# A change to a kernel

A Trainium2 kernel in raw Bass. Each change is traced through the code before it is run; then its result is given, and at the end why.

## The inputs

From the reference program:

~~~python
kernel_name = 'mk_adaln_d2_jaxref_r8_ca90e5'
~~~

The reference program's inputs, by name, type and shape:

~~~text
L0_attn_hidden_states: float32 [8, 256, 128]
L0_attn_Wq: float32 [128, 128]
L0_attn_bq: float32 [128]
L0_attn_Wv: float32 [128, 128]
L0_attn_bv: float32 [128]
L0_attn_anomaly_matrix: float32 [128, 128]
L0_ffn_router_w: float32 [128, 8]
L0_ffn_router_b: float32 [8]
L0_ffn_sw1: float32 [128, 256]
L0_ffn_sb1: float32 [256]
L0_ffn_sw2: float32 [256, 128]
L0_ffn_sb2: float32 [128]
L0_ffn_rw1: float32 [8, 128, 256]
L0_ffn_rb1: float32 [8, 256]
L0_ffn_rw2: float32 [8, 256, 128]
L0_ffn_rb2: float32 [8, 128]
L0_c: float32 [8, 128]
L0_wmod: float32 [128, 768]
L1_attn_Wq: float32 [128, 128]
L1_attn_bq: float32 [128]
L1_attn_Wk: float32 [128, 128]
L1_attn_bk: float32 [128]
L1_attn_Wv: float32 [128, 128]
L1_attn_bv: float32 [128]
L1_attn_temperature: float32 [16, 1, 1]
L1_ffn_gate_w: float32 [8, 128]
L1_ffn_w_gate: float32 [8, 128, 176]
L1_ffn_w_up: float32 [8, 128, 176]
L1_ffn_w_down: float32 [8, 176, 128]
L1_ffn_sw_gate: float32 [128, 176]
L1_ffn_sw_up: float32 [128, 176]
L1_ffn_sw_down: float32 [176, 128]
L1_ffn_shared_gate_w: float32 [1, 128]
L1_c: float32 [8, 128]
L1_wmod: float32 [128, 768]
~~~

## The kernel

This version passes the check below. Parts that the changes do not touch are left out, as marked.

~~~python
from contextlib import ExitStack
import concourse.bass as bass
from concourse import mybir
D = 128
B, S = 8, 256
TOK = B * S
NT = TOK // D
TPB = S // D
NP = B // 2
TPP = NT // NP
PT = TOK // NP
E = 8
H0 = 256
C0 = H0 // D
H1 = 176
F1 = (E + 1) * H1
C1 = -(-F1 // D)
FP = C1 * D
HEADS, DH = 16, 8
HPG = 4
NG = B * HEADS // HPG
GPB = HEADS // HPG
GPP = NG // NP
GT = HPG * DH * 2
KVR = 4
LAG = 4
GR = 4
STEPS0 = (E + 1) * C0
EPS = 1e-5
def two_block_adaln(nc, a, out, scratch):
    fp32, fp32r = mybir.dt.float32, mybir.dt.float32r
    bf16, u32 = mybir.dt.bfloat16, mybir.dt.uint32
    ACT, ALU, AX = mybir.ActivationFunctionType, mybir.AluOpType, mybir.AxisListType
    with ExitStack() as ctx:
        def sb(name, shape, dt=fp32):
            return ctx.enter_context(nc.sbuf_tensor(name, shape, dt))
        def sem(name):
            return ctx.enter_context(nc.semaphore(name))
        X = sb("X", [128, NT, D])
        SC = sb("SC", [128, NT, D])
        AO = SC
        XT = sb("XT", [128, TOK])
        XH = sb("XH", [128, 2, PT], fp32r)
        XL = sb("XL", [128, 2, PT], fp32r)
        qT = sb("qT", [128, TOK])
        with ExitStack() as early:
            def sb_early(name, shape, dt=fp32):
                return early.enter_context(nc.sbuf_tensor(name, shape, dt))
            PR = sb_early("PR", [128, NT, S])
            PRT = sb_early("PRT", [128, B, TPB, S])
            tqT = sb_early("tqT", [128, TOK])
            V = sb_early("V", [128, NT, D])
            w0q = sb_early("w0q", [128, D]); w0v = sb_early("w0v", [128, D]); w0a = sb_early("w0a", [128, D])
            b0v = sb_early("b0v", [128, D])
            mrow0 = sb_early("mrow0", [128, B, D])
        EX = sb("EX", [128, 3, HPG, 2 * S])
        VS = sb("VS", [128, 2, GPP, S], fp32r)
        KS = sb("KS", [128, 2, GPP, S], fp32r)
        HH = tqT
        ident = sb("ident", [128, 128])
        ones = sb("ones", [128, 128])
        iota = sb("iota", [128, E])
        yT = sb("yT", [128, 2, PT])
        tmp = sb("tmp", [128, 4, PT])
        hidf = tmp[:, 2:4, :]
        hidf0 = tmp
        with ExitStack() as first:
            stage0 = first.enter_context(nc.sbuf_tensor("stage0", [128, 2 * STEPS0 * D], fp32))
        with ExitStack() as between:
            EX3 = between.enter_context(nc.sbuf_tensor("EX3", [128, HPG, 2 * S], fp32))
        hidh = sb("hidh", [128, 3, PT], fp32r)
        hidl = sb("hidl", [128, 3, PT], fp32r)
        O = sb("O", [128, 2, GPB, S])
        def ex1(g, j):
            return EX[:, g % 4, j, :] if g % 4 < 3 else EX3[:, j, :]
        stage1 = tmp[:, :, :].rearrange("p r n -> p (r n)")[:, 0:FP]
        b0q = sb("b0q", [128, 1])
        rw0 = sb("rw0", [128, E]); rb0 = sb("rb0", [128, E])
        ub0 = sb("ub0", [128, E + 1, C0]); sb2 = sb("sb2", [128, 1])
        db0 = sb("db0", [128, D])
        w1q = sb("w1q", [128, D]); w1vk = sb("w1vk", [128, 2 * D]); b1q = sb("b1q", [128, 1])
        b1v = sb("b1v", [128, D]); b1kt = sb("b1kt", [128, 2, D])
        temp = sb("temp", [128, 2])
        rw1 = sb("rw1", [128, E + 1])
        WH = sb("WH", [128, 3 * FP], fp32r)
        WL = sb("WL", [128, 3 * FP], fp32r)
        wmod = sb("wmod", [128, 2, 6 * D])
        act_out = wmod[:, :, :].rearrange("p l n -> p (l n)").rearrange("p (r n) -> p r n", r=3)
        cT = sb("cT", [128, 2, B]); scT = sb("scT", [128, 2, B])
        G = sb("G", [128, GR, PT])
        mrow1 = sb("mrow1", [128, B, D])
        mcol = sb("mcol", [128, 2, 6, B])
        gtmc = sb("gtmc", [128, 2, B])
        st = sb("st", [128, NT, 6]); mv = sb("mv", [128, 4, NT, 2])
        ve = sb("ve", [128, 4, NT]); rstd = sb("rstd", [128, 4, NT])
        mhalf = sb("mhalf", [128, NT]); phalf = sb("phalf", [128, NT])
        dg = tmp[:, 0:4:3, :].rearrange("p r (t d) -> p r t d", d=D); ss = sb("ss", [128, NT]); nrm = sb("nrm", [128, NT])
        rn = sb("rn", [128, NT])
        nm0 = sb("nm0", [128, NT]); warm = sb("warm", [128, 1]); gr = sb("gr", [B, 2 * D]); grt = sb("grt", [B, 2 * D]); Z0 = sb("Z0", [128, NT])
        nz = sb("nz", [128, NT])
        ctmp = tmp[:, 1, :].rearrange("p (r t d) -> p r t d", r=2, d=D)
        RP = 2 * TPP
        lg = sb("lg", [128, RP, E + 1]); ld = sb("ld", [128, RP, E + 1]); ex = sb("ex", [128, RP, E + 1])
        nmr = sb("nmr", [128, RP]); top = sb("top", [128, RP, 8]); tix = sb("tix", [128, RP, 8], u32)
        tif = sb("tif", [128, RP, 2]); tden = sb("tden", [128, RP]); trc = sb("trc", [128, RP])
        tw = sb("tw", [128, RP, 2]); oh = sb("oh", [128, RP, 2, E])
        W = sb("W", [128, RP, E + 1]); res = sb("res", [128, RP, E + 1])
        WT = sb("WT", [128, 2, PT])
# ... lines 109 to 114 left out
        P = ctx.enter_context(nc.psum_tensor("P", [128, 8, PT], fp32))
        names = ["ld_c", "ld_i", "ld_mod0", "ld_mod1", "ld_b", "ld_w0", "ld_v0", "ld_up0", "ld_down0", "ld_w1", "ld_r1", "silu_done",
# ... lines 117 to 120 left out
                 "s0_ps", "nm0_ready", "p0_ready", "pt_ps", "pt_sb", "c0_ps", "c0_read", "x0_ready",
                 "w0_high", "w0_low", "zeroed", "stage_loaded", "w1_high", "w1_low",
                 "xh_ready", "xl_ready", "r_ps", "rd_ready", "rex_ready", "w_ready", "wt_ps", "wt_sb",
                 "up_ps", "act_ready", "bc_read", "high_ready", "low_ready", "down_done",
                 "y_sb", "z_ps", "z_read", "g_ps", "u_ps", "gact_ready", "u_read",
                 "q1_ps", "q1_sb", "kv_ps",
                 "kvs_ready", "s1_ps", "nm1_ready", "e1_ready", "rz_ready", "qs_ready", "c1_ps",
# ... lines 128 to 141 left out
        def per_partition(v, n):
            return v.rearrange("(p n) -> p n", n=n)
        def tiles(p):
            return range(TPP * p, TPP * p + TPP)
        def half(p):
            return slice(TPP * (p % 2), TPP * (p % 2) + TPP)
        def summed(n):
            return min(n, NP) * STEPS0 + max(n - NP, 0) * C1
        def cols(p):
            return slice(PT * p, PT * p + PT)
        def block0(i):
            return (i + E * C0) % STEPS0
        def experts_of(n):
            i = n % C1
            rows = range(i * D, i * D + D)
            return sorted({min(r // H1, E) for r in rows})
        def gate_loads(q):
            return 1 if q < NP * E else len(experts_of(q - NP * E))
        def gates_loaded(q):
            return 16 * sum(gate_loads(m) for m in range(q % GR, q + 1, GR))
        def gates_used(q):
            return C0 * (q + 1) if q < NP * E else NP * E * C0 + q - NP * E + 1
        N_LD = {"ld_c": 3, "ld_i": 1, "ld_mod0": 1, "ld_mod1": 1, "ld_b": 7, "ld_w0": 3, "ld_v0": 2, "ld_up0": 2, "ld_down0": 2, "ld_w1": 6, "ld_r1": 2}
        @block.sync
        def _(sp):
            def load(dst, src, name):
                sp.dma_start(dst, src).then_inc(s[name], 16)
            def load_x(p):
                sp.dma_start(X[:, TPP * p:TPP * p + TPP, :],
                             a["x"].rearrange("(t p) d -> p t d", p=128)[:, TPP * p:TPP * p + TPP, :]
                             ).then_inc(ld_x[p], 16)
# ... lines 173 to 187 left out
            ups = stage0[:, 0:STEPS0 * D].rearrange("p (e h) -> p e h", e=E + 1)
            downs = stage0[:, STEPS0 * D:].rearrange("p (e c d) -> p e c d", e=E + 1, c=C0)
            load(ups[:, 0:E, :], a["L0_ffn_rw1"].rearrange("e d h -> d e h"), "ld_up0")
            load(ups[:, E, :], a["L0_ffn_sw1"], "ld_up0")
# ... lines 192 to 196 left out
            load(rb0[:, :], a["L0_ffn_router_b"].partition_broadcast(128), "ld_b")
            load(ub0[:, :, :], a["ub0T"].rearrange("p (e c) -> p e c", c=C0), "ld_b")
            load(sb2[:, :], per_partition(a["L0_ffn_sb2"], 1), "ld_b")
            sp.wait_ge(s["pool_const"], 4)
# ... lines 201 to 216 left out
            def load_experts_1(w):
                sp.wait_ge(s["zeroed"], w + 1)
                if w < 2:
# ... lines 220 to 222 left out
                    sp.dma_start(stage1[:, E * H1:F1], a[shared]).then_inc(s["stage_loaded"], 16)
                else:
                    n = E * H1 // D
                    down = stage1.rearrange("p (c d) -> p c d", d=D)
# ... lines 227 to 232 left out
            def gates_store(n):
                sp.wait_ge(s["wt_sb"], n + 1)
                sp.dma_start(scratch["gw"][n, 0:E + n // NP, :], WT[0:E + n // NP, n % 2, :]).then_inc(gw_out, 16)
            def gate_load(q):
                if q < NP * E:
                    n, first = q // E, q % E == 0
                else:
                    n, first = NP + (q - NP * E) // C1, (q - NP * E) % C1 == 0
                if first:
                    sp.wait_ge(gw_out, 16 * (n + 1))
                if q >= GR:
                    sp.wait_ge(s["bc_read"], gates_used(q - GR))
                if q < NP * E:
                    sp.dma_start(G[:, q % GR, :], scratch["gw"][n, q % E, :].partition_broadcast(D)
# ... lines 247 to 254 left out
            def kv_store(p, part=None):
                for t in tiles(p) if part is None else tiles(p)[2 * part:2 * part + 2]:
                    sp.wait_ge(s["kvs_ready"], t + 1)
                    sp.dma_start(scratch["kv"][:, t * D:(t + 1) * D, :].rearrange("o p c -> p o c"),
                                 kvs[:, t % KVR, :, :].bitcast(fp32)).then_inc(kv_out[t % KVR], 16)
            def kv_load(p, heads=range(HPG)):
                for r in range(KVR):
                    sp.wait_ge(kv_out[r], 16 * TPP * (p + 1) // KVR)
                if p >= 2:
                    sp.wait_ge(s["s1_ps"], HPG * GPP * (p - 1))
                for j in heads:
                    for dst, parts in ((VS, (0, 1, 0)), (KS, (2, 2, 3))):
                        for n, o in enumerate(parts):
                            src = scratch["kv"][o, cols(p), :].rearrange(
                                "(g j d h) c -> j d g (h c)", j=HPG, d=DH, h=2)[j]
                            sp.dma_start(dst[32 * j + DH * n:32 * j + DH * n + DH, p % 2, :, :].bitcast(fp32), src
                                         ).then_inc(kv_in[p], 16)
            def attention_out(b):
                sp.wait_ge(s["o1_ready"], GPB * (b + 1))
                for j in range(HPG):
                    dst = scratch["ao"][b * S:(b + 1) * S, :].rearrange(
                        "(g j d h) c -> j d g (h c)", j=HPG, d=DH, h=2)[j]
                    sp.dma_start(dst, O[32 * j:32 * j + DH, b % 2, :, :]).then_inc(ao_out[b], 16)
                sp.wait_ge(ao_out[b], 16 * HPG)
                sp.dma_start(AO[:, TPB * b:TPB * b + TPB, :],
                             scratch["ao"][b * S:(b + 1) * S, :].rearrange("(t p) c -> p t c", p=128)
                             ).then_inc(ao_in[b], 16)
            def store_rows(p):
                sp.wait_ge(s["z_read"], NP + p + 1)
                sp.dma_start(out.rearrange("(t p) d -> p t d", p=128)[:, TPP * p:TPP * p + TPP, :],
                             X[:, TPP * p:TPP * p + TPP, :]).then_inc(stored, 16)
# ... lines 286 to 331 left out
        def _(pool):
# ... lines 333 to 338 left out
            def root(k, p):
                pool.wait_ge(s[f"ve_ready{k}"], p + 1)
                ts = slice(TPP * p, TPP * p + TPP)
                nc.gpsimd.tensor_tensor(rstd[:, k, ts], ve[:, k, ts], mhalf[:, 0:TPP], ALU.pow
                                        ).then_inc(s[f"rstd_ready{k}"], 1)
            def norm(p):
                pool.wait_ge(s["ss_ready"], p + 1)
                ts = slice(TPP * p, TPP * p + TPP)
                nc.gpsimd.tensor_tensor(nrm[:, ts], ss[:, ts], phalf[:, 0:TPP], ALU.pow
                                        ).then_inc(s["nrm_ready"], 1)
            def add_attention0(b):
                pool.wait_ge(s["c0_read"], b + 1)
                ts = slice(TPB * b, TPB * b + TPB)
                nc.gpsimd.tensor_tensor(X[:, ts, :], X[:, ts, :], ctmp[:, b % 2, :, :], ALU.add
                                        ).then_inc(s["x0_ready"], 1)
            def low_input(l, p):
                n = NP * l + p
                pool.wait_ge(s["xh_ready"], n + 1)
                nc.gpsimd.tensor_tensor(XL[:, p % 2, :], XT[:, cols(p)], XH[:, p % 2, :].bitcast(fp32), ALU.subtract
                                        ).then_inc(s["xl_ready"], 1)
            root(0, 0)
            root(0, 1)
# ... lines 361 to 375 left out
            def low_part(u, source):
                pool.wait_ge(s["high_ready"], u + 1)
                if u >= 3:
                    pool.wait_ge(s["down_done"], u - 2)
                nc.gpsimd.tensor_tensor(hidl[:, u % 3, :], source, hidh[:, u % 3, :].bitcast(fp32), ALU.subtract
                                        ).then_inc(s["low_ready"], 1)
# ... lines 382 to 390 left out
            def clear(w):
                if w == 0:
                    pool.wait_ge(s["down_done"], summed(NP))
                    pool.wait_ge(s["low_ready"], NP * STEPS0)
                else:
                    pool.wait_ge(s["w1_low"], 4 * w)
                if w < 2:
                    nc.gpsimd.memset(stage1[:, F1:FP], 0.0).then_inc(s["zeroed"], 1)
                else:
                    nc.gpsimd.memset(stage1[:, FP - D:FP], 0.0).then_inc(s["zeroed"], 1)
            def split(w, q):
                pool.wait_ge(s["stage_loaded"], 16 * (2, 4, 7)[w])
                c = slice(q * FP // 4, (q + 1) * FP // 4)
                d = slice(w * FP + q * FP // 4, w * FP + (q + 1) * FP // 4)
                nc.gpsimd.tensor_copy(WH[:, d], stage1[:, c]).then_inc(s["w1_high"], 1)
                pool.wait_ge(s["w1_high"], 4 * w + q + 1)
                nc.gpsimd.tensor_tensor(WL[:, d], stage1[:, c], WH[:, d].bitcast(fp32), ALU.subtract
                                        ).then_inc(s["w1_low"], 1)
            def queries(g):
                pool.wait_ge(s["rz_ready"], g + 1)
                pool.wait_ge(s["q1_sb"], g // GPP + 1)
                if g >= 2:
                    pool.wait_ge(s["c1_ps"], g - 1)
                q = qT[:, GT * g:GT * g + GT].rearrange("p (j d h) -> p j d h", j=HPG, d=DH)
                for h in range(2):
                    last = nc.gpsimd.tensor_tensor(
                        qs4[:, g % 2, :, h, :, :],
                        q[:, :, :, h].unsqueeze(2).broadcast_to([128, HPG, HPG, DH]),
                        rz1[:, g % 4, :, h].unsqueeze(2).unsqueeze(3).broadcast_to([128, HPG, HPG, DH]), ALU.mult)
                last.then_inc(s["qs_ready"], 1)
            def attention_residual(b):
                ts = slice(TPB * b, TPB * b + TPB)
                pool.wait_ge(ao_in[b], 16)
                nc.gpsimd.tensor_tensor(AO[:, ts, :], AO[:, ts, :],
                                        mrow1[:, b, :].unsqueeze(1).broadcast_to([128, TPB, D]), ALU.mult
                                        ).then_inc(s["gated"], 1)
                pool.wait_ge(s["gated"], b + 1)
                nc.gpsimd.tensor_tensor(X[:, ts, :], X[:, ts, :], AO[:, ts, :], ALU.add).then_inc(s["x1_ready"], 1)
# ... lines 429 to 458 left out
        def _(dve):
            v = nc.vector
            step = [0]
            def link(ins):
                step[0] += 1
                ins.then_inc(s["v_step"], 1)
                dve.wait_ge(s["v_step"], step[0])
            def guard(dst, gate, tmp):
                v.tensor_scalar(tmp, gate, 0.0, 2.0, ALU.is_ge, ALU.mult)
                link(v.scalar_tensor_tensor(out=gate, in0=gate, scalar=-1.0, in1=gate, op0=ALU.mult, op1=ALU.max))
                link(v.tensor_scalar(gate, gate, 0.25, None, ALU.max))
                return v.scalar_tensor_tensor(out=dst, in0=tmp, scalar=-1.0, in1=gate,
                                              op0=ALU.add, op1=ALU.mult)
            def pair(p):
                return slice(TPP * p, TPP * p + TPP)
            def ln_stats(k, p, half=None):
                ts = {None: tiles(p), 0: tiles(p)[0:2], 1: tiles(p)[2:4]}[half]
                if k == 1:
                    dve.wait_ge(s["x0_ready"], 2 * p + (1 if half == 0 else 2))
                if k == 3:
                    dve.wait_ge(s["x1_ready"], 2 * p + (1 if half == 0 else 2))
                for t in ts:
                    last = v.bn_stats(st[:, t, :], X[:, t, :])
# ... lines 482 to 489 left out
            def ln_apply(k, p, half=None):
                dve.wait_ge(s[f"rstd_ready{k}"], p + 1)
                if k >= 1:
                    dve.wait_ge(s[f"xt_ps{k - 1}"], p + 1)
                for t in {None: tiles(p), 0: tiles(p)[0:2], 1: tiles(p)[2:4]}[half]:
                    last = v.tensor_scalar(SC[:, t, :], X[:, t, :], mv[:, k, t, 0:1],
                                           rstd[:, k, t:t + 1], ALU.subtract, ALU.mult)
                if half != 0:
                    last.then_inc(s[f"xn_ready{k}"], 1)
            def router_logits(l, p):
                n, n9, ts = NP * l + p, E + l, half(p)
                dve.wait_ge(s["r_ps"], n + 1)
                R = P[:, MISC, 0:TPP * n9].rearrange("p (t e) -> p t e", e=n9)
# ... lines 503 to 544 left out
            def gate_experts(l, p):
                n = NP * l + p
                dve.wait_ge(s["down_done"], summed(n + 1))
                if n >= 2:
                    dve.wait_ge(s["z_ps"], n - 1)
                bank = (bank_y0, bank_y1)[l][p]
                for h in range(2):
                    b = 2 * p + h
                    last = v.tensor_scalar(yT[:, n % 2, h * S:(h + 1) * S], P[:, bank, h * S:(h + 1) * S],
                                           sb2[:, :] if l == 0 else 0.0, mcol[:, l, 5, b:b + 1], ALU.add, ALU.mult)
                last.then_inc(s["y_sb"], 1)
            def add_experts(l, p):
                n = NP * l + p
                dve.wait_ge(s["z_ps"], n + 1)
                v.tensor_tensor(X[:, pair(p), :], X[:, pair(p), :],
                                P[:, MISC, :].rearrange("p (t d) -> p t d", d=D), ALU.add
                                ).then_inc(s["z_read"], 1)
                dve.wait_ge(s["z_read"], n + 1)
            def kv_values(t):
                n = t // 2
                dve.wait_ge(s["kv_ps"], n + 1)
                ps = P[:, bank_kv(n), (t % 2) * 2 * D:(t % 2) * 2 * D + 2 * D]
                v.tensor_tensor(kvf[:, t % 2, 0, :], ps[:, 0:D], b1v[:, :], ALU.add)
                link(v.scalar_tensor_tensor(out=kvf[:, t % 2, 1, :], in0=ps[:, D:2 * D],
                                            scalar=temp[:, t % 2:t % 2 + 1], in1=b1kt[:, t % 2, :],
                                            op0=ALU.mult, op1=ALU.add))
            def kv_parts(t):
                if t >= KVR:
                    dve.wait_ge(kv_out[t % KVR], 16 * (t // KVR))
                link(v.tensor_copy(kvs[:, t % KVR, 0:4:2, :], kvf[:, t % 2, :, :]))
                v.tensor_tensor(kvs[:, t % KVR, 1:4:2, :], kvf[:, t % 2, :, :],
                                kvs[:, t % KVR, 0:4:2, :].bitcast(fp32), ALU.subtract
                                ).then_inc(s["kvs_ready"], 1)
            def kv(*ts):
                for t in ts:
                    kv_values(t)
                    kv_parts(t)
# ... lines 582 to 594 left out
            def gate_rows():
                dve.wait_ge(s["gate_ps"], 1)
                v.tensor_copy(gr[:, :], P[0:B, bank_mod[1], ROWS_AT:ROWS_AT + 2 * D]).then_inc(s["gate_sb"], 1)
                dve.wait_ge(s["gate_sb"], 1)
                guard(gr[:, :], gr[:, :], grt[:, :]).then_inc(s["rows_ready"], 1)
            def squares_sum(p):
                dve.wait_ge(s["ss_ps"], p + 1)
                v.tensor_copy(ss[:, pair(p)], P[:, bank_ss[p], 0:TPP]).then_inc(s["ss_ready"], 1)
            def norms(p):
                dve.wait_ge(s["nrm_ready"], p + 1)
                link(v.tensor_scalar(rn[:, pair(p)], nrm[:, pair(p)], 1e-9, None, ALU.add))
                link(v.reciprocal(rn[:, pair(p)], rn[:, pair(p)]))
                if p >= 2:
                    dve.wait_ge(s["rn_ps"], p - 1)
                v.tensor_tensor(dg[:, p % 2, :, :], ident[:, :].unsqueeze(1).broadcast_to([128, TPP, D]),
                                rn[:, pair(p)].unsqueeze(2).broadcast_to([128, TPP, D]), ALU.mult
                                ).then_inc(s["dg_ready"], 1)
            def unit_input(p):
                dve.wait_ge(s["rn_ps"], p + 1)
                v.tensor_tensor(XT[:, cols(p)], XT[:, cols(p)], P[:, bank_rn[p], :], ALU.mult
                                ).then_inc(s["xt_sb0"], 1)
            def values(p):
                dve.wait_ge(s["v0_ps"], p + 1)
                v.tensor_tensor(V[:, pair(p), :],
                                P[:, bank_v0[p], :].rearrange("p (t d) -> p t d", d=D),
                                b0v[:, :].unsqueeze(1).broadcast_to([128, TPP, D]), ALU.add).then_inc(s["v0_sb"], 1)
            def maxima0(b):
                dve.wait_ge(s["s0_ps"], b + 1)
                ts = slice(TPB * b, TPB * b + TPB)
                v.tensor_reduce(nm0[:, ts], P[:, bank_s0(b), :].rearrange("p (i t) -> p i t", i=TPB),
                                AX.X, ALU.max, negate=True).then_inc(s["nm0_ready"], 1)
            def context0(b):
                dve.wait_ge(s["c0_ps"], b + 1)
# ... lines 628 to 639 left out
            def low_weights(n):
                dve.wait_ge(s["w0_high"], n + 1)
                c = slice(4 * D * n, 4 * D * n + 4 * D)
                v.tensor_tensor(WL[:, c], stage0[:, c], WH[:, c].bitcast(fp32), ALU.subtract
                                ).then_inc(s["w0_low"], 1)
            def statistics0(p):
                dve.wait_ge(ld_x[p], 16)
                ln_stats(0, p)
# ... lines 648 to 711 left out
            for u in range(NP * STEPS0):
                p, i = divmod(u, STEPS0)
                if i >= C0:
                    q = p * E + i // C0 - 1
                    dve.wait_ge(gate_in[q % GR], gates_loaded(q))
                    dve.wait_ge(s["act_ready"], u + 1)
                    if u >= 4:
                        dve.wait_ge(s["low_ready"], u - 3)
                    v.tensor_tensor(hidf0[:, u % 4, :], P[:, bank_up(u), :], G[:, q % GR, :],
                                    ALU.mult).then_inc(s["bc_read"], 1)
                if p + 1 < NP:
                    if i == 4:
# ... lines 724 to 749 left out
            def maxima(g, h):
                bank = bank_s1(g, 2 * h)
                dve.wait_ge(s["s1_ps"], HPG * g + 2 * h + 2)
                v.tensor_reduce(nm1[:, g % 4, 2 * h:2 * h + 2, :],
                                P[:, bank:bank + 2, :].rearrange("p j (h s) -> p (j h) s", h=2),
                                AX.X, ALU.max, negate=True).then_inc(s["nm1_ready"], 1)
            def denominators(g):
                dve.wait_ge(s["e1_ready"], HPG * (g + 1))
                if g >= 4:
                    dve.wait_ge(s["qs_ready"], g - 3)
                v.reciprocal(rz1[:, g % 4, :, :], Z1[:, g % 4, :, :]).then_inc(s["rz_ready"], 1)
            def outputs(g):
                b = g // GPB
                dve.wait_ge(s["c1_ps"], g + 1)
                if b >= 2 and g % GPB == 0:
                    dve.wait_ge(ao_out[b - 2], 16 * HPG)
                v.tensor_copy(O[:, b % 2, g % GPB, :], P[:, BANK_C1, 0:S]).then_inc(s["o1_ready"], 1)
            maxima(0, 0)
            maxima(0, 1)
            kv((NP - 2) * TPP + 1)
            for g in range(NG):
                if g >= 3:
                    outputs(g - 3)
                if g + 1 < NG:
                    maxima(g + 1, 0)
                if g == 0:
# ... lines 776 to 778 left out
                if g in (1, 2):
                    kv(2 * TPP + 1 + g)
                if g == 3:
                    add_experts(0, NP - 1)
                if g in (3, 4):
                    ln_stats(2, NP - 1, g - 3)
                if g == 5:
                    ln_apply(2, NP - 1)
                if g in (8, 10, 12, 14):
                    kv_values((NP - 1) * TPP + g // 2 - 4)
                if g in (9, 11, 13, 15):
                    kv_parts((NP - 1) * TPP + g // 2 - 4)
                if g in (12, 14):
                    ln_stats(3, 0, g // 2 - 6)
                if g in (16, 17):
                    ln_apply(3, 0, g - 16)
                if g in (20, 22):
                    ln_stats(3, 1, g // 2 - 10)
                if g == 23:
                    ln_apply(3, 1)
                if g in (21, 27):
                    router_logits(1, g // 27)
                if g in (24, 25, 26):
                    router_weights(1, 0, g - 24)
                if g in (29, 30, 31):
                    router_weights(1, 1, g - 29)
                if g + 1 < NG:
                    maxima(g + 1, 1)
            denominators(NG - 1)
            outputs(NG - 3)
            outputs(NG - 2)
            outputs(NG - 1)
            base = NP * STEPS0
            for n in range(NP * C1):
                p, i = divmod(n, C1)
                dve.wait_ge(s["u_ps"], n + 1)
                dve.wait_ge(s["gact_ready"], n + 1)
                v.tensor_tensor(P[:, bank_u(n), :], act_out[:, n % 3, :], P[:, bank_u(n), :], ALU.mult
                                ).then_inc(s["u_read"], 1)
                dve.wait_ge(s["u_read"], n + 1)
                q = NP * E + n
                dve.wait_ge(gate_in[q % GR], gates_loaded(q))
                if n >= 2:
                    dve.wait_ge(s["low_ready"], base + n - 1)
                v.tensor_tensor(hidf[:, n % 2, :], P[:, bank_u(n), :], G[:, q % GR, :],
                                ALU.mult).then_inc(s["bc_read"], 1)
                if p in (1, 2):
                    if i == 4:
                        router_logits(1, p + 1)
                    if i in (6, 8, 9):
                        router_weights(1, p + 1, (6, 8, 9).index(i))
                if p in (0, 1):
                    if i in (5, 7):
                        ln_stats(3, p + 2, i // 2 - 2)
                    if i in (11, 12):
                        ln_apply(3, p + 2, i - 11)
                if p >= 1:
                    if i == 3:
                        gate_experts(1, p - 1)
                    if i == 7:
                        add_experts(1, p - 1)
            gate_experts(1, NP - 1)
            add_experts(1, NP - 1)
        @block.scalar
        def _(act):
            sc = nc.scalar
# ... lines 845 to 848 left out
            def modulate0(p):
                act.wait_ge(s["xt_ps0"], p + 1)
                act.wait_ge(s["mod_done"], 1)
                for h in range(2):
                    b = 2 * p + h
                    last = sc.activation(XT[:, b * S:(b + 1) * S], P[:, bank_xt0[p], h * S:(h + 1) * S],
                                         ACT.Identity, bias=mcol[:, 0, 0, b:b + 1], scale=mcol[:, 0, 1, b:b + 1])
                last.then_inc(s["hh_ready"], 1)
            def squares(p):
                act.wait_ge(s["hh_ready"], 2 * p + 1)
                sc.activation(HH[:, cols(p)], XT[:, cols(p)], ACT.Square).then_inc(s["hh_ready"], 1)
            def high_weights(n):
                c = slice(4 * D * n, 4 * D * n + 4 * D)
                sc.activation(WH[:, c], stage0[:, c], ACT.Copy).then_inc(s["w0_high"], 1)
            def queries0(p):
                act.wait_ge(s["q0_ps"], p + 1)
                sc.activation(qT[:, cols(p)], P[:, bank_q0[p], :], ACT.Identity, bias=b0q[:, :]).then_inc(s["q0_sb"], 1)
            def anomaly_queries(p):
                act.wait_ge(s["tq_ps"], p + 1)
                sc.activation(tqT[:, cols(p)], P[:, bank_tq[p], :], ACT.Copy, scale=D ** -0.5).then_inc(s["tq_sb"], 1)
            def modulate(k, p):
                l, m = ((0, 3), (1, 0), (1, 3))[k - 1]
                act.wait_ge(s[f"xt_ps{k}"], p + 1)
                for h in range(2):
                    b = 2 * p + h
                    last = sc.activation(XT[:, b * S:(b + 1) * S], P[:, MISC, h * S:(h + 1) * S], ACT.Identity,
                                         bias=mcol[:, l, m, b:b + 1], scale=mcol[:, l, m + 1, b:b + 1])
                last.then_inc(s[f"xt_sb{k}"], 1)
            def high_input(l, p):
                act.wait_ge(s[f"xt_sb{(1, 3)[l]}"], p + 1)
                if p >= 2:
                    act.wait_ge(s[("up_ps", "u_ps")[l]], (p - 1) * (STEPS0, C1)[l])
                sc.activation(XH[:, p % 2, :], XT[:, cols(p)], ACT.Copy).then_inc(s["xh_ready"], 1)
            def router_exp(l, p):
                act.wait_ge(s["rd_ready"], NP * l + p + 1)
                sc.activation(ex[:, half(p), 0:E + l], ld[:, half(p), 0:E + l], ACT.Exp).then_inc(s["rex_ready"], 1)
            def weights_out(l, p):
                n, n9 = NP * l + p, E + l
                act.wait_ge(s["wt_clear"], 1)
                act.wait_ge(s["wt_ps"], n + 1)
                sc.activation(WT[0:n9, p % 2, :], P[0:n9, MISC, :], ACT.Copy).then_inc(s["wt_sb"], 1)
            def numerators(b):
                act.wait_ge(s["nm0_ready"], b + 1)
                for i in range(TPB):
                    t = TPB * b + i
                    sc.activation(PR[:, t, :], P[:, bank_s0(b), i * S:(i + 1) * S], ACT.Exp,
                                  bias=nm0[:, t:t + 1], accum_out=Z0[:, t:t + 1]).then_inc(s["p0_ready"], 1)
            def numerators_back(b):
                act.wait_ge(s["pt_ps"], b + 1)
                sc.activation(PRT[:, b, :, :], P[:, bank_pt(b), :].rearrange("p (j q) -> p j q", j=TPB),
                              ACT.Copy).then_inc(s["pt_sb"], 1)
# ... lines 900 to 947 left out
            def queries_out(p):
                act.wait_ge(s["q1_ps"], p + 1)
                sc.activation(qT[:, cols(p)], P[:, MISC, :], ACT.Identity, bias=b1q[:, :]).then_inc(s["q1_sb"], 1)
            def high_part(u, source):
                if u >= 3:
                    act.wait_ge(s["down_done"], u - 2)
                sc.activation(hidh[:, u % 3, :], source, ACT.Copy).then_inc(s["high_ready"], 1)
            act.wait_ge(s["ld_b"], 16 * N_LD["ld_b"])
            act.wait_ge(s["ld_w1"], 16 * N_LD["ld_w1"])
            def high0(u):
                p, i = divmod(u, STEPS0)
                if i >= C0:
                    act.wait_ge(s["bc_read"], p * E * C0 + i - C0 + 1)
                    high_part(u, hidf0[:, u % 4, :])
                else:
                    act.wait_ge(s["act_ready"], u + 1)
                    high_part(u, act_out[:, u % 3, :])
            for u in range(NP * STEPS0):
                p, i = divmod(u, STEPS0)
                act.wait_ge(s["up_ps"], u + 1)
                e, c = divmod(block0(i), C0)
                if i < C0 and p >= 1:
                    act.wait_ge(s["low_ready"], (p - 1) * STEPS0 + C0)
                sc.activation(act_out[:, u % 3, :] if i < C0 else P[:, bank_up(u), :], P[:, bank_up(u), :], ACT.Gelu,
                              bias=ub0[:, e, c:c + 1]).then_inc(s["act_ready"], 1)
                if u >= 1:
# ... lines 974 to 1012 left out
            def high1(n):
                act.wait_ge(s["bc_read"], NP * E * C0 + n + 1)
                high_part(base + n, hidf[:, n % 2, :])
            for n in range(NP * C1):
                p, i = divmod(n, C1)
                act.wait_ge(s["g_ps"], n + 1)
                if n >= 3:
                    act.wait_ge(s["u_read"], n - 2)
                else:
                    act.wait_ge(s["low_ready"], base)
                sc.activation(act_out[:, n % 3, :], P[:, bank_g(n), :], ACT.Silu).then_inc(s["gact_ready"], 1)
                if n >= 1:
                    high1(n - 1)
# ... lines 1026 to 1038 left out
        def _(pe):
            mm = nc.tensor.matmul
            reader = {}
            def claim(bank, who, value):
                if bank in reader:
                    pe.wait_ge(*reader[bank])
                reader[bank] = (s[who], value)
            def split_mm(bank, w, m, xh, xl, start, stop):
                mm(P[:, bank, :], WH[:, w:w + m], xh, start=start, stop=False)
                mm(P[:, bank, :], WL[:, w:w + m], xh, start=False, stop=False)
                return mm(P[:, bank, :], WH[:, w:w + m], xl, start=False, stop=stop)
            def modulation(k):
                l, m0, m1 = ((0, 0, 2), (0, 2, 6), (1, 0, 6))[k]
                for m in range(m0, m1):
                    at = mod_at[k] + (m - m0) * B
                    last = mm(P[:, bank_mod[k], at:at + B], wmod[:, l, m * D:(m + 1) * D],
                              scT[:, l, :], start=True, stop=True)
                last.then_inc(s["mod_ps"], 1)
                reader[bank_mod[k]] = (s["mod_sb"], min(2 * k, 2) + 1)
            def warm_up(n):
                for _ in range(n):
                    mm(P[:, BANK_WARM, 0:2 * D], ones[:, 0:D // 2].bitcast(bf16), ones[:, :].bitcast(bf16),
                       start=True, stop=True)
            def transpose_tokens(k, p, bank):
                pe.wait_ge(s[f"xn_ready{k}"], p + 1)
                claim(bank, f"xt_sb{k}", p + 1)
                for i, t in enumerate(tiles(p)):
                    last = nc.tensor.transpose(P[:, bank, i * D:(i + 1) * D], SC[:, t, :], ident[:, :])
                last.then_inc(s[f"xt_ps{k}"], 1)
            def transpose0(p):
                transpose_tokens(0, p, bank_xt0[p])
                reader[bank_xt0[p]] = (s["hh_ready"], 2 * p + 1)
            def gate_rows():
                for l in range(2):
                    at = ROWS_AT + l * D
                    last = mm(P[0:B, bank_mod[1], at:at + D], scT[:, l, :], wmod[:, l, 2 * D:3 * D],
                              start=True, stop=True)
                last.then_inc(s["gate_ps"], 1)
            def squares_sum(p):
                pe.wait_ge(s["pool_const"], 3)
                pe.wait_ge(s["hh_ready"], 2 * p + 2)
                claim(bank_ss[p], "ss_ready", p + 1)
                for i, t in enumerate(tiles(p)):
                    last = mm(P[:, bank_ss[p], i:i + 1], HH[:, t * D:(t + 1) * D], ones[:, 0:1], start=True, stop=True)
                last.then_inc(s["ss_ps"], 1)
            def norms(p):
                pe.wait_ge(s["dg_ready"], p + 1)
                claim(bank_rn[p], "xt_sb0", p + 1)
                mm(P[:, bank_rn[p], :], ones[:, :], dg[:, p % 2, :, :].rearrange("p t d -> p (t d)"),
                   start=True, stop=True).then_inc(s["rn_ps"], 1)
            def project_q0(p):
                pe.wait_ge(s["xt_sb0"], p + 1)
                claim(bank_q0[p], "q0_sb", p + 1)
                mm(P[:, bank_q0[p], :], w0q[:, :], XT[:, cols(p)], start=True, stop=True).then_inc(s["q0_ps"], 1)
            def project_v0(p):
                claim(bank_v0[p], "v0_sb", p + 1)
                for i, t in enumerate(tiles(p)):
                    last = mm(P[:, bank_v0[p], i * D:(i + 1) * D], XT[:, t * D:(t + 1) * D], w0v[:, :],
                              start=True, stop=True)
                last.then_inc(s["v0_ps"], 1)
            def anomaly_queries(p):
                pe.wait_ge(s["q0_sb"], p + 1)
                claim(bank_tq[p], "tq_sb", p + 1)
                mm(P[:, bank_tq[p], :], w0a[:, :], qT[:, cols(p)], start=True, stop=True).then_inc(s["tq_ps"], 1)
            def scores0(b):
                pe.wait_ge(s["tq_sb"], b // 2 + 1)
                claim(bank_s0(b), "p0_ready", TPB * (b + 1))
                for i in range(TPB):
                    t = TPB * b + i
                    last = mm(P[:, bank_s0(b), i * S:(i + 1) * S], qT[:, t * D:(t + 1) * D],
                              tqT[:, b * S:(b + 1) * S], start=True, stop=True)
                last.then_inc(s["s0_ps"], 1)
            def transpose_numerators(b):
                pe.wait_ge(s["p0_ready"], TPB * (b + 1))
                claim(bank_pt(b), "pt_sb", b + 1)
                for j in range(TPB):
                    for i in range(TPB):
                        last = nc.tensor.transpose(P[:, bank_pt(b), j * S + i * D:j * S + (i + 1) * D],
                                                   PR[:, TPB * b + i, j * D:(j + 1) * D], ident[:, :])
                last.then_inc(s["pt_ps"], 1)
            def context0(b):
                pe.wait_ge(s["pt_sb"], b + 1)
                pe.wait_ge(s["v0_sb"], b // 2 + 1)
                claim(bank_c0(b), "c0_read", b + 1)
                for i in range(TPB):
                    for j in range(TPB):
                        last = mm(P[:, bank_c0(b), i * D:(i + 1) * D], PRT[:, b, j, i * D:(i + 1) * D],
                                  V[:, TPB * b + j, :], start=(j == 0), stop=(j == TPB - 1))
                last.then_inc(s["c0_ps"], 1)
            def route(l, p):
                n, n9, k = NP * l + p, E + l, (1, 3)[l]
                pe.wait_ge(s[f"xt_sb{k}"], p + 1)
                claim(MISC, "rd_ready", n + 1)
                for i, t in enumerate(tiles(p)):
                    last = mm(P[:, MISC, i * n9:(i + 1) * n9], XT[:, t * D:(t + 1) * D],
                              (rw0, rw1)[l][:, :], start=True, stop=True)
                last.then_inc(s["r_ps"], 1)
            def weights_back(l, p):
                n, n9 = NP * l + p, E + l
                pe.wait_ge(s["w_ready"], n + 1)
                claim(MISC, "wt_sb", n + 1)
                for i, t in enumerate(tiles(p)):
                    last = nc.tensor.transpose(P[0:n9, MISC, i * D:(i + 1) * D],
                                               W[:, TPP * (p % 2) + i, 0:n9], ident[:, :])
                last.then_inc(s["wt_ps"], 1)
            def tokens_back(l, p):
                n = NP * l + p
                pe.wait_ge(s["y_sb"], n + 1)
                claim(MISC, "z_read", n + 1)
                for i in range(TPP):
                    last = nc.tensor.transpose(P[:, MISC, i * D:(i + 1) * D], yT[:, n % 2, i * D:(i + 1) * D],
                                               ident[:, :])
                last.then_inc(s["z_ps"], 1)
            def project_q(p):
                pe.wait_ge(s["xt_sb2"], p + 1)
                claim(MISC, "q1_sb", p + 1)
                mm(P[:, MISC, :], w1q[:, :], XT[:, cols(p)], start=True, stop=True).then_inc(s["q1_ps"], 1)
            def project_kv(n):
                claim(bank_kv(n), "kvs_ready", 2 * n + 2)
                for i in range(2):
                    t = 2 * n + i
                    last = mm(P[:, bank_kv(n), i * 2 * D:(i + 1) * 2 * D], XT[:, t * D:(t + 1) * D],
                              w1vk[:, :], start=True, stop=True)
                last.then_inc(s["kv_ps"], 1)
            pe.wait_ge(s["pool_const"], 1)
# ... lines 1164 to 1233 left out
            def down0(u):
                p, i = divmod(u, STEPS0)
                if u == 0:
                    pe.wait_ge(s["w0_low"], 2 * STEPS0 // 4)
                if i == 0:
                    claim(bank_y0[p], "y_sb", p + 1)
                pe.wait_ge(s["high_ready"], u + 1)
                pe.wait_ge(s["low_ready"], u + 1)
                last = split_mm(bank_y0[p], (STEPS0 + block0(i)) * D, D, hidh[:, u % 3, :], hidl[:, u % 3, :],
                                i == 0, i == STEPS0 - 1)
                last.then_inc(s["down_done"], 1)
                if i == C0:
                    pe.wait_ge(s["wt_sb"], p + 1)
                    mm(P[:, bank_y0[p], :], db0[:, :], WT[:, p % 2, :], start=False, stop=False)
            for u in range(NP * STEPS0):
                p, i = divmod(u, STEPS0)
                if i == 0:
                    pe.wait_ge(s["xl_ready"], p + 1)
                if i < C0:
                    claim(bank_up(u), "act_ready", u + 1)
                else:
                    claim(bank_up(u), "bc_read", p * E * C0 + i - C0 + 1)
                split_mm(bank_up(u), block0(i) * D, D, XH[:, p % 2, :], XL[:, p % 2, :], True, True
                         ).then_inc(s["up_ps"], 1)
                if u >= LAG:
# ... lines 1259 to 1275 left out
                if p >= 2 and i == 3:
                    project_kv(2 * p - 3)
            def scores(g, half):
                p = g // GPP
                if g % GPP == 0:
                    pe.wait_ge(kv_in[p], 16 * 6 * HPG)
                for j in (2 * half, 2 * half + 1):
                    claim(bank_s1(g, j), "e1_ready", HPG * g + j + 1)
                    for h in range(2):
                        last = mm(P[:, bank_s1(g, j), h * S:(h + 1) * S],
                                  KS[32 * j:32 * j + 3 * DH, p % 2, g % GPP, h * D:(h + 1) * D],
                                  VS[32 * j:32 * j + 3 * DH, p % 2, g % GPP, :], start=True, stop=True)
                    last.then_inc(s["s1_ps"], 1)
            def context(g, h):
                if h == 0:
                    claim(BANK_C1, "o1_ready", g + 1)
                    pe.wait_ge(s["qs_ready"], g + 1)
                for j in range(HPG):
                    last = mm(P[32 * j:32 * j + 32, BANK_C1, 0:S],
                              qs4[:, g % 2, j, h, :, :].rearrange("p r d -> p (r d)"),
                              ex1(g, j)[:, h * S:(h + 1) * S], start=(h == 0), stop=(h == 1))
                if h == 1:
                    last.then_inc(s["c1_ps"], 1)
            scores(0, 0)
            down0(NP * STEPS0 - 4)
            scores(0, 1)
            for u in range(NP * STEPS0 - 3, NP * STEPS0):
                down0(u)
            scores(1, 0)
            project_kv(2 * NP - 3)
            for g in range(NG):
                for half in range(2):
                    if g + 1 < NG and (g, half) != (0, 0):
                        scores(g + 1, half)
                    if g >= 2:
                        context(g - 2, half)
                if g == 2:
                    tokens_back(0, NP - 1)
                if g == 6:
                    transpose_tokens(2, NP - 1, MISC)
                if g in (7, 11):
                    project_kv(2 * NP - 2 + g // 11)
                if g == 18:
                    pe.wait_ge(s["ld_r1"], 16 * N_LD["ld_r1"])
                if g in (18, 24):
                    transpose_tokens(3, g // 24, MISC)
                if g in (20, 26):
                    route(1, g // 26)
                if g == 21:
                    project_q(NP - 1)
                if g == 27:
                    weights_back(1, 0)
            for half in range(2):
                context(NG - 2, half)
            pe.wait_ge(s["w1_low"], 12)
            def gate_up(n):
                p, i = divmod(n, C1)
                if i == 0:
                    pe.wait_ge(s["xl_ready"], NP + p + 1)
                claim(bank_u(n), "bc_read", NP * E * C0 + n + 1)
                split_mm(bank_u(n), FP + i * D, D, XH[:, p % 2, :], XL[:, p % 2, :], True, True).then_inc(s["u_ps"], 1)
                claim(bank_g(n), "gact_ready", n + 1)
                split_mm(bank_g(n), i * D, D, XH[:, p % 2, :], XL[:, p % 2, :], True, True).then_inc(s["g_ps"], 1)
            gate_up(0)
            for half in range(2):
                context(NG - 1, half)
            base = NP * STEPS0
            def down1(n):
                p, i = divmod(n, C1)
                u = base + n
                if i == 0:
                    claim(bank_y1[p], "y_sb", NP + p + 1)
                pe.wait_ge(s["high_ready"], u + 1)
                pe.wait_ge(s["low_ready"], u + 1)
                last = split_mm(bank_y1[p], 2 * FP + i * D, D, hidh[:, u % 3, :], hidl[:, u % 3, :],
                                i == 0, i == C1 - 1)
                last.then_inc(s["down_done"], 1)
            for n in range(NP * C1):
                p, i = divmod(n, C1)
                if n >= 1:
                    gate_up(n)
                if n >= LAG:
                    down1(n - LAG)
                if n == 2:
                    weights_back(1, 1)
                if p in (1, 2):
                    if i == 2:
                        transpose_tokens(3, p + 1, MISC)
                    if i == 4:
                        route(1, p + 1)
                    if i == 11:
                        weights_back(1, p + 1)
                if p >= 1 and i == 7:
                    tokens_back(1, p - 1)
            for n in range(NP * C1 - LAG, NP * C1):
                down1(n)
            tokens_back(1, NP - 1)
bank_xt0 = [4, 5, 5, 5]
bank_ss = [2, 1, 2, 6]
bank_rn = [7, 2, 7, 6]
bank_q0 = [4, 4, 6, 7]
bank_v0 = [7, 7, 7, 6]
bank_tq = [6, 6, 7, 6]
bank_mod = [0, 3, 3]
mod_at = [0, 0, 4 * B]
ROWS_AT = 2 * D
BANK_WARM = 7
MISC = 7
BANK_C1 = 6
bank_y0 = [5, 6, 5, 6]
bank_y1 = [5, 4, 5, 4]
def bank_up(u):
    return u % 4
def bank_kv(n):
    return 4 if n < 2 * NP - 3 else MISC
def bank_s0(b):
    return b % 2
def bank_pt(b):
    return 2 + b % 2
def bank_c0(b):
    return 4 + b % 2
def bank_s1(g, j):
    return 2 * ((2 * g + j // 2) % 3) + j % 2
def bank_g(n):
    return n % 2
def bank_u(n):
    return (2, 6, 3)[n % 3]
_NAMED = ["L0_wmod", "L1_wmod", "L0_attn_anomaly_matrix", "L0_attn_bq", "L0_attn_bv",
          "L0_ffn_router_w", "L0_ffn_router_b", "L0_ffn_sw1", "L0_ffn_sw2", "L0_ffn_sb2",
          "L0_ffn_rw1", "L0_ffn_rw2", "L0_ffn_rb2", "L1_attn_Wq", "L1_attn_Wk", "L1_attn_Wv",
          "L1_attn_bq", "L1_attn_bk", "L1_attn_bv", "L1_ffn_w_gate", "L1_ffn_w_up",
          "L1_ffn_w_down", "L1_ffn_sw_gate", "L1_ffn_sw_up", "L1_ffn_sw_down"]
def kernel(**inputs):
    import numpy as np
    import concourse.bacc as bacc
    from concourse.bass_utils import run_bass_kernel_spmd as run
    arrays = {n: np.ascontiguousarray(inputs[n]) for n in _NAMED}
    def put(name, array):
        arrays[name] = np.ascontiguousarray(array)
    put("x", np.asarray(inputs["L0_attn_hidden_states"]).reshape(TOK, D))
    put("c0T", np.asarray(inputs["L0_c"]).T)
    put("c1T", np.asarray(inputs["L1_c"]).T)
    put("WqT0", np.asarray(inputs["L0_attn_Wq"]).T)
    put("WvT0", np.asarray(inputs["L0_attn_Wv"]).T)
    ub = np.concatenate([np.asarray(inputs["L0_ffn_rb1"]), np.asarray(inputs["L0_ffn_sb1"])[None]])
    put("ub0T", ub.reshape((E + 1) * C0, D).T)
    put("tempT", np.repeat(np.asarray(inputs["L1_attn_temperature"]).reshape(2, HEADS // 2), 2 * DH, axis=1).T)
    put("gate_wT", np.asarray(inputs["L1_ffn_gate_w"]).T)
    put("shared_gateT", np.asarray(inputs["L1_ffn_shared_gate_w"]).T)
    put("ident", np.eye(128, dtype=np.float32))
    put("iota", np.arange(E, dtype=np.float32))
    nc = bacc.Bacc("TRN2", target_bir_lowering=False, num_devices=1, dynamic_dma_scratch_size=8192)
    aps = {n: nc.dram_tensor(f"in_{n}", v.shape, mybir.dt.float32, kind="ExternalInput").ap()
           for n, v in arrays.items()}
    out = nc.dram_tensor("out", (TOK, D), mybir.dt.float32, kind="ExternalOutput").ap()
    scratch = {"kv": nc.dram_tensor("kv_parts", (4, TOK, D), mybir.dt.float32, kind="Internal").ap(),
               "gr": nc.dram_tensor("gate_cols", (2, B, D), mybir.dt.float32, kind="Internal").ap(),
               "gw": nc.dram_tensor("gate_rows", (2 * NP, E + 1, PT), mybir.dt.float32, kind="Internal").ap(),
               "ao": nc.dram_tensor("attention_rows", (TOK, D), mybir.dt.float32, kind="Internal").ap()}
    two_block_adaln(nc, aps, out, scratch)
    r = run(nc, [{f"in_{n}": v for n, v in arrays.items()}], core_ids=[0])
    return r.results[0]["out"].reshape(B, S, D)
~~~

## The check

Each version is built for the chip and then run in the instruction-level simulator with its race detector on. The run must end, and the outputs must be finite and agree with the reference within bounds. A version can fail by a data race, a semaphore race, a deadlock, NaN or inf, wrong values, a read of memory that it has not written, or a refusal by the build. The simulator fills memory that was never written with NaN and refuses most reads of bytes that still belong to an earlier tile.

## Change 1, to the kernel above

~~~diff
--- before.py
+++ after.py
@@ -806,11 +806,11 @@
                     maxima(g + 1, 1)
             denominators(NG - 1)
             outputs(NG - 3)
-            outputs(NG - 2)
-            outputs(NG - 1)
             base = NP * STEPS0
             for n in range(NP * C1):
                 p, i = divmod(n, C1)
+                if n in (1, 2):
+                    outputs(NG - 3 + n)
                 dve.wait_ge(s["u_ps"], n + 1)
                 dve.wait_ge(s["gact_ready"], n + 1)
                 v.tensor_tensor(P[:, bank_u(n), :], act_out[:, n % 3, :], P[:, bank_u(n), :], ALU.mult
@@ -1303,7 +1303,18 @@
                 down0(u)
             scores(1, 0)
             project_kv(2 * NP - 3)
+            def gate_up(n):
+                p, i = divmod(n, C1)
+                if i == 0:
+                    pe.wait_ge(s["xl_ready"], NP + p + 1)
+                claim(bank_u(n), "bc_read", NP * E * C0 + n + 1)
+                split_mm(bank_u(n), FP + i * D, D, XH[:, p % 2, :], XL[:, p % 2, :], True, True).then_inc(s["u_ps"], 1)
+                claim(bank_g(n), "gact_ready", n + 1)
+                split_mm(bank_g(n), i * D, D, XH[:, p % 2, :], XL[:, p % 2, :], True, True).then_inc(s["g_ps"], 1)
             for g in range(NG):
+                if g == NG - 1:
+                    pe.wait_ge(s["w1_low"], 12)
+                    gate_up(0)
                 for half in range(2):
                     if g + 1 < NG and (g, half) != (0, 0):
                         scores(g + 1, half)
@@ -1327,16 +1338,7 @@
                     weights_back(1, 0)
             for half in range(2):
                 context(NG - 2, half)
-            pe.wait_ge(s["w1_low"], 12)
-            def gate_up(n):
-                p, i = divmod(n, C1)
-                if i == 0:
-                    pe.wait_ge(s["xl_ready"], NP + p + 1)
-                claim(bank_u(n), "bc_read", NP * E * C0 + n + 1)
-                split_mm(bank_u(n), FP + i * D, D, XH[:, p % 2, :], XL[:, p % 2, :], True, True).then_inc(s["u_ps"], 1)
-                claim(bank_g(n), "gact_ready", n + 1)
-                split_mm(bank_g(n), i * D, D, XH[:, p % 2, :], XL[:, p % 2, :], True, True).then_inc(s["g_ps"], 1)
-            gate_up(0)
+            gate_up(1)
             for half in range(2):
                 context(NG - 1, half)
             base = NP * STEPS0
@@ -1352,7 +1354,7 @@
                 last.then_inc(s["down_done"], 1)
             for n in range(NP * C1):
                 p, i = divmod(n, C1)
-                if n >= 1:
+                if n >= 2:
                     gate_up(n)
                 if n >= LAG:
                     down1(n - LAG)
@@ -1397,9 +1399,9 @@
 def bank_s1(g, j):
     return 2 * ((2 * g + j // 2) % 3) + j % 2
 def bank_g(n):
-    return n % 2
+    return (3, 1)[n % 2]
 def bank_u(n):
-    return (2, 6, 3)[n % 3]
+    return (2, 0, 6)[n % 3]
 _NAMED = ["L0_wmod", "L1_wmod", "L0_attn_anomaly_matrix", "L0_attn_bq", "L0_attn_bv",
           "L0_ffn_router_w", "L0_ffn_router_b", "L0_ffn_sw1", "L0_ffn_sw2", "L0_ffn_sb2",
           "L0_ffn_rw1", "L0_ffn_rw2", "L0_ffn_rb2", "L1_attn_Wq", "L1_attn_Wk", "L1_attn_Wv",
~~~

### Trace

1. The diff, in order.
- DVE tail: `outputs(NG - 2)` and `outputs(NG - 1)` leave the place before the block-1 loop. They now run at the head of n=1 and n=2. Touched: `O`, bank 6, `c1_ps`, `o1_ready`.
- PE: `gate_up` is defined earlier. `pe.wait_ge(s["w1_low"], 12)` and `gate_up(0)` run at the head of g=31, before `context(29, ...)`.
- PE: after `context(NG - 2)`, `gate_up(1)` stands where the wait, the definition and `gate_up(0)` stood.
- PE block-1 loop: `gate_up(n)` from n=2.
- `bank_g`: (0,1) becomes (3,1). `bank_u`: (2,6,3) becomes (2,0,6).

2. Constants: NG=32, GPB=4, STEPS0=18, base=72, C1=13, FP=1664, PT=512, NP·E·C0=64.

3. Does `gate_up(0)` overwrite live scores? `bank_s1(30, j)`: 60%3=0 gives banks 0,1 for j=0,1, and 61%3=1 gives banks 2,3. `bank_s1(31, j)`: 62%3=2 gives banks 4,5, and 63%3=0 gives banks 0,1. `scores(31, *)` is issued in the g=30 trip, so none follows. `claim(2)` waits e1_ready 4·30+2+1=123, and `claim(3)` waits 124. The maxima read the banks before those exponentials. Banks 2 and 3 are closed by these claims.

4. `gate_up(1)`: bank 0 was last claimed by `scores(31,1)` with j=2, value 127; bank 1 carries 128. Both claims wait. `gate_up(2)` takes bank 6, whose reader is `o1_ready` 32 from `context(31)`. `gate_up(3)` returns to bank 2 and waits bc_read 65; `bank_g(2)`=3 waits gact_ready 1. The y banks are 5 and 4, MISC is 7. No two uses share a bank without a claim.

5. Can the new order stop itself? PE: `gate_up(0)`, context(29), context(30), `gate_up(1)`, context(31), `gate_up(2)`. `context(31,0)` claims bank 6 and waits o1_ready 31, given by `outputs(30)` at the head of DVE n=1. DVE n=0 needs u_ps 1, gact_ready 1 and the gate row q=32. `gate_up(0)` gives u_ps and g_ps; ACT's Silu(0) gives gact_ready. `outputs(31)` at n=2 waits c1_ps 32 before u_ps 3 is asked for, so `gate_up(2)`'s wait on o1_ready 32 can be met. The printed lines hold no cycle.

6. Two orders are in lines left out. On Pool, the last `split` must come before `queries(31)`, which waits c1_ps 30, because PE now waits w1_low 12 before context(29). On SP, `gate_load(32)` and `gate_load(33)` must come before `attention_out(7)`, which waits o1_ready 32. Neither order is printed, so no verdict rests on them.

7. The moved waits. Before the change DVE executed `outputs(31)`, with its wait c1_ps 32, ahead of n=0. So every product of n=0 came after all of context(31). That wait is now behind n=0 and n=1. What relied on it?

8. `hidf` lies in `tmp` rows 2 and 3, and `stage1` is the first 1664 columns of `tmp`, reaching past row 2. DVE n=0 writes `hidf[:, 0, :]`. It waits u_ps 1, and PE passed w1_low 12 before `gate_up(0)`. All reads of `stage1` are over.

9. `hidh` and `hidl`. The allocation code opens `first`, allocates `stage0`, and leaves the block. It then opens `between`, allocates `EX3` as [128, 4, 512] fp32 (8192 bytes per partition), and leaves that block too. Next come `hidh` and `hidl`, [128, 3, 512] each, 6144 bytes. A tensor is deallocated on exit from its context, so the next allocations take the same bytes. `hidh[:, 0, :]` covers bytes 0..2047, which is `EX3` j=0. `hidl[:, 0, :]` starts at 6144 and covers `EX3` j=3.

10. Who still reads `EX3`? `ex1(g, j)` returns `EX3[:, j, :]` when g%4 is 3. For g=31, 31%4=3. So PE's `context(31, h)` reads `ex1(31, 0..3)` as the moving operand, i.e. `EX3`.

11. Who writes `hidh` slot 0 next? u=base+0=72, 72%3=0. ACT at n=1: wait g_ps 2, Silu(1), then `high1(0)`: `act.wait_ge(s["bc_read"], NP * E * C0 + n + 1)`, that is 65. `high_part(72)` waits down_done 70, met by the finished block 0 (72). Then `sc.activation(hidh[:, 0, :], ...)`. Neither wait names c1_ps.

12. Does anything carry c1_ps 32 indirectly? bc_read 65 comes from DVE n=0, which now runs before `outputs(30)` and `outputs(31)`. g_ps 2 comes from `gate_up(1)`, issued before context(31). Matmuls complete in program order, so g_ps 2 proves context(30) done but says nothing of context(31). In the other direction, context(31) waits o1_ready 31, qs_ready 32 and the bank-6 claim; none depends on ACT's `high_ready` 73. The two accesses are unordered both ways.

13. Could an unseen ACT wait ahead of the block-1 loop close this? A wait for c1_ps 32 there would hold back Silu(0), hence DVE n=0, hence `outputs(30)`, hence context(31), and would never end. The loop from `act.wait_ge(s["g_ps"], n + 1)` to `high1(n - 1)` is printed whole and has no such wait. The gap cannot be closed from hidden lines and still run.

14. Timing. context(31) can start only after DVE n=0 signals bc_read 65 and `outputs(30)` has copied bank 6. ACT may write `hidh` slot 0 as soon as Silu(1) is over after the same bc_read 65. The write lands beside or before PE's reads of `EX3` j=0. Pool's `low_part(72)` then writes `hidl` slot 0 over j=3, gated only by high_ready 73 and down_done 70. Whichever wins in time, no semaphore orders the pair.

15. Old order, for contrast: DVE n=0 followed c1_ps 32, so bc_read 65 implied the last read of `EX3`. The removed order was that guard.

16. Remaining places. `outputs(31)` writes `O` half 1, and its `ao_out` wait is at g=28, unchanged. `context(29..31)` still get their claims on bank 6. In the down products, `down1(0)` claims bank 5 with e1_ready 126. These stand.

17. Weighing. The aliasing of `EX3` with `hidh`/`hidl` is unguarded on every schedule. A hang would need an unfavourable order in unseen lines. Wrong values could follow from the same overwrite, but the race detector should report the pair first. The forecast is a data race between PE's `context(31)` reads of `EX3` and ACT's first block-1 write of `hidh`.

Verdict before the run: it fails with a data race (chance of passing: 5 in 100).

### Result

The version failed with a data race.

~~~text
RaceCondition: Single-core race (core 0)
WRITE(hidh) without proper synchronization with prior op READ(EX3) which is PE instruction #1287, but this WRITE is only synchronized with PE instructions through #1286.
Prior Instruction I-6270 :  PE Matmult wait:S[qs_ready]>=32 out=[dt.float32@P_set+3072:[[4096, 32], [1, 256]]] in=[dt.float32@EX3_set:[[2048, 128], [1, 256]], dt.float32@qs4_set+256:[[512, 128], [1, 32]]] start_tensor_calc=True stop_tensor_calc=False tile_size=(128, 32) tile_position=(0, 0) 
Current Instruction I-4042 : ACT Activation wait:S[down_done]>=70 out=[dt.float32r@hidh_set:[[1536, 128], [1, 512]]] in=[dt.float32@tmp_set+1024:[[2048, 128], [1, 512]], 0, 1, 0] func=ActivationFunctionType.Copy  update:S[high_ready]++1
~~~

## Trying a fix

Steps 9 to 12 found this. I-4042 is `high_part(72)`, whose down_done 70 wait is met; I-6270, PE #1287, opens `context(31, 0)`. ACT is ordered only through #1286. A c1_ps 32 wait before `hidh` restores the order; high_ready 73 passes it to Pool's `hidl`.

~~~diff
--- before.py
+++ after.py
@@ -1013,4 +1013,6 @@
             def high1(n):
                 act.wait_ge(s["bc_read"], NP * E * C0 + n + 1)
+                if n == 0:
+                    act.wait_ge(s["c1_ps"], NG)
                 high_part(base + n, hidf[:, n % 2, :])
             for n in range(NP * C1):
~~~

The last matmul of `context(31, 1)` gives c1_ps 32, so all reads of `EX3` precede both writes. No printed cycle arises: ACT has already issued Silu(0) and Silu(1), which let DVE pass n=0 and run `outputs(30)`, which frees bank 6 for `context(31)`. The remaining risk is SP's unprinted order of `gate_load(33)` and `attention_out(7)`: the latter first would deadlock. A later race hidden by this one is less likely, so a pass is expected. Chance of passing: 82 in 100.

The patched version passed the check.

The run confirms the added wait in the simulator; on a chip the patched version was not run. It cures the fault: `high1(0)` now waits for the last reader of `EX3`, and Pool's `low_part(72)` follows through `high_ready` 73. It gives up only the overlap of ACT's first block-1 copy, and what queues behind it, with `context(31)`. The change's early `gate_up` calls stay. The forecast's deadlock on SP's unprinted order did not occur.

## Why change 1 failed

The deciding rule is from the code and the message: reuse of bytes by another engine needs a wait, direct or indirect, that covers the last reader. In the passing kernel, `outputs(NG - 1)` supplied it indirectly, by holding DVE for all of `context(31)` before trip n=0. A chip would be exposed too: engines synchronise only through semaphores (chip timing not run).

The trace in hindsight. Step 12 decided it, with steps 9 to 11. Step 13 concludes too much: lines 1026 to 1038, left out after `high1(n - 1)`, may continue the loop body, and a wait for `c1_ps` 32 there in trip n=0 would come after Silu(0) and could be met. The race shows that no such wait covered the read. Step 3's remark that the maxima precede the exponentials rests on left-out ACT lines. Step 6 left two hidden orders open, Pool's last `split` against `queries(31)` and SP's gate loads against `attention_out(7)`; the patched version keeps the changed PE and DVE order and ran to its end, so in the simulator neither deadlocks. Step 6 missed a third: `gate_up(0)` also waits for `xl_ready` 5 before `context(29)`, so Pool's `low_input(1, 0)` must come before `queries(31)` too; that order is not printed, and the patched run got past it. Step 14 says that the write lands beside or before PE's reads; the message shows only that it is not ordered after them. Step 14's `hidl` overlap on j=3 is not named by the message.

To carry over. When a consumer's wait is moved later in a queue, list every buffer whose reuse depended on it indirectly, including tensors allocated over a closed stack's bytes, and check which semaphore still covers the last reader.
